# A change to a kernel

A Trainium2 kernel in Tile for eight cores. Each change is traced through the code before it is run; then its result is given, and at the end why.

## The inputs

From the reference program:

~~~python
kernel_name = 'mk_recurrent_d1_jaxref_r4_cca3bb'
~~~

The reference program's inputs, by name, type and shape, before any split over the cores:

~~~text
L0_attn_x: bfloat16 [4, 512, 512]
L0_attn_W_Q: bfloat16 [16, 512, 128]
L0_attn_W_K: bfloat16 [16, 512, 128]
L0_attn_W_V: bfloat16 [16, 512, 128]
L0_attn_W_O: bfloat16 [16, 128, 512]
L0_attn_b_Q: bfloat16 [16, 128]
L0_attn_b_K: bfloat16 [16, 128]
L0_attn_b_V: bfloat16 [16, 128]
L0_attn_b_O: bfloat16 [512]
L0_ffn_gate_w: bfloat16 [1408, 512]
L0_ffn_up_w: bfloat16 [1408, 512]
L0_ffn_down_w: bfloat16 [512, 1408]
L0_ffn_gate_s: bfloat16 [1408]
L0_ffn_up_s: bfloat16 [1408]
L0_ffn_down_s: bfloat16 [512]
~~~

## The kernel

This version passes the check below.

~~~python
import math
import concourse.bass as bass
import concourse.libnrt as libnrt
from concourse import mybir
from concourse.masks import make_identity
from concourse.replica_groups import get_dma_mask_from_physical
AF = mybir.ActivationFunctionType
ALU = mybir.AluOpType
AX = mybir.AxisListType
ET = mybir.EngineType
BF = mybir.dt.bfloat16
F32 = mybir.dt.float32
ALL = ("core_a", "core_b", "hbm")
NH = 8
NI = 176
NC_I = 11
SC = 1.0 / math.sqrt(128.0)
LO, HI = 1e-25, 1e20
def input_shard_spec():
    return {
        "L0_attn_x": (("core_a", "core_b"), None, None),
        "L0_attn_W_Q": ("hbm", None, None),
        "L0_attn_W_K": ("hbm", None, None),
        "L0_attn_W_V": ("hbm", None, None),
        "L0_attn_W_O": ("hbm", None, None),
        "L0_attn_b_Q": ("hbm", None),
        "L0_attn_b_K": ("hbm", None),
        "L0_attn_b_V": ("hbm", None),
        "L0_ffn_gate_w": (ALL, None),
        "L0_ffn_up_w": (ALL, None),
        "L0_ffn_down_w": (ALL, None),
        "L0_ffn_gate_s": (ALL,),
        "L0_ffn_up_s": (ALL,),
        "L0_ffn_down_s": (ALL,),
    }
def _target(arm, r):
    node = arm.pa.node_id
    lg = arm.logical - arm.logical % 8 + r
    pa = libnrt.PhysicalAddress.from_phys(libnrt.logical_to_physical_core_id(lg, node), node)
    return pa, get_dma_mask_from_physical(arm.pa.phys, pa.phys)
def _nbits(m):
    return bin(m).count("1")
def kernel(tc, ins, outs):
    nc = tc.nc
    I = {k[3:]: v for k, v in ins.items()}
    out = outs[0]
    x = I["attn_x"]
    with tc.sbuf_pool(name="const", bufs=1) as cp, tc.sbuf_pool(name="work", bufs=3) as wp, \
            tc.psum_pool(name="ps", bufs=2) as pp:
        x_sb = cp.tile([128, 4, 512], BF, name="x_sb")
        xm = cp.tile([128, 2, 512], BF, name="xm")
        vec = cp.tile([16, 128], BF, name="vec")
        gw = cp.tile([88, 2, 512], BF, name="gw")
        uw = cp.tile([88, 2, 512], BF, name="uw")
        raw = cp.tile([128, 2, 4, 176], BF, name="raw")
        gub = cp.tile([128, 2, 176], BF, name="gub")
        dw = cp.tile([64, 1408], BF, name="dw")
        fsc = cp.tile([64, 1], BF, name="fsc")
        fsf = cp.tile([64, 1], F32, name="fsf")
        WQ = cp.tile([128, NH, 512], BF, name="WQ")
        WK = cp.tile([128, NH, 512], BF, name="WK")
        WV = cp.tile([128, NH, 512], BF, name="WV")
        WO = cp.tile([128, NH, 512], BF, name="WO")
        bO = cp.tile([128, 512], BF, name="bO")
        mine = cp.tile([128, 2112], BF, name="mine")
        every = cp.tile([128, 8, 2112], BF, name="every")
        xn = cp.tile([128, 4, 512], BF, name="xn")
        xnT = cp.tile([128, 4, 512], BF, name="xnT")
        xnTm = cp.tile([128, 4, 256], BF, name="xnTm")
        bVb = cp.tile([128, NH, 128], BF, name="bVb")
        acc = cp.tile([128, 4, 512], F32, name="acc")
        sp = cp.tile([128, 4, 512], BF, name="sp")
        srecv = cp.tile([128, 2, 512], BF, name="srecv")
        stot = cp.tile([128, 2, 512], BF, name="stot")
        gr = cp.tile([128, 8, 2, 512], BF, name="gr")
        for t, eng in ((0, nc.sync), (3, nc.scalar), (1, nc.sync), (2, nc.sync)):
            eng.dma_start(out=x_sb[:, t, :], in_=x[0, 128 * t:128 * t + 128, :])
        for w, wname in ((gw, "ffn_gate_w"), (uw, "ffn_up_w")):
            nc.sync.dma_start(out=w[:], in_=I[wname].rearrange("(a p) d -> p a d", a=2))
        def wload(dst, name, lo, hi):
            nc.sync.dma_start(out=dst[:, lo:hi, :],
                              in_=I[name][lo:hi].rearrange("h (p c) e -> p h (c e)", p=128))
        for lo, hi in ((0, 1), (1, 2), (2, 4), (4, 6), (6, 8)):
            wload(WQ, "attn_W_Q", lo, hi)
            wload(WK, "attn_W_K", lo, hi)
            wload(WV, "attn_W_V", lo, hi)
            if lo == 0:
                for k, bname in enumerate(("attn_b_Q", "attn_b_K")):
                    nc.sync.dma_start(out=vec[8 * k:8 * k + 8, :], in_=I[bname][:, :])
                nc.sync.dma_start(out=bVb[:], in_=I["attn_b_V"].rearrange("(o h) e -> o h e", o=1).broadcast_to([128, NH, 128]))
                for k, sname in enumerate(("ffn_gate_s", "ffn_up_s")):
                    nc.sync.dma_start(out=gub[:, k, :],
                                      in_=I[sname].rearrange("(o i) -> o i", o=1).broadcast_to([128, 176]))
            if lo == 1:
                nc.sync.dma_start(out=dw[:], in_=I["ffn_down_w"][:, :])
            nc.sync.dma_start(out=WO[:, lo:hi, :], in_=I["attn_W_O"][lo:hi].rearrange("h e d -> e h d"))
        nc.sync.dma_start(out=bO[:], in_=I["attn_b_O"].rearrange("(o d) -> o d", o=1).broadcast_to([128, 512]))
        warm = cp.tile([128, 128], BF, name="warm")
        nc.vector.memset(warm[:], 0.0)
        tiny = cp.tile([128, 1], F32, name="tiny")
        nc.vector.memset(tiny[:], 1.0)
        mhalf = cp.tile([128, 1], F32, name="mhalf")
        nc.vector.memset(mhalf[:], -0.5)
        ident = cp.tile([128, 128], BF, name="ident")
        mv = cp.tile([128, 4, 2], F32, name="mv")
        rstd = cp.tile([128, 4], F32, name="rstd")
        ve = cp.tile([128, 4], F32, name="ve")
        nmean = cp.tile([128, 1], F32, name="nmean")
        bcol = cp.tile([128, 16], F32, name="bcol")
        stt = [cp.tile([128, 6], F32, name=f"st{t}") for t in range(3)]
        scr = cp.tile([128, 512], BF, name="scr")
        etiny = cp.tile([128, 2], F32, name="etiny")
        def warmup(n):
            pwm = pp.tile([128, 128], F32, name="z", bufs=1)
            for _ in range(n):
                nc.tensor.matmul(pwm[:], warm[:], warm[:], start=True, stop=True)
        def bn(t):
            nc.vector.bn_stats(stt[t][:], x_sb[:, t, :])
        def aggr(t):
            nc.vector.bn_aggr(mv[:, t, :], stt[t][:])
        def rsq(t):
            eng = nc.gpsimd if t in (1, 3) else nc.vector
            eng.tensor_scalar(out=ve[:, t:t + 1], in0=mv[:, t, 1:2], scalar1=1e-5, scalar2=None, op0=ALU.add)
            nc.gpsimd.tensor_tensor(out=rstd[:, t:t + 1], in0=ve[:, t:t + 1], in1=mhalf[:], op=ALU.pow)
        def apply(t):
            nc.vector.tensor_scalar(out=xn[:, t, :], in0=x_sb[:, t, :], scalar1=mv[:, t, 0:1],
                                    scalar2=rstd[:, t:t + 1], op0=ALU.subtract, op1=ALU.mult)
        def act_mean(t):
            nc.scalar.activation(scr[:], x_sb[:, t, :], AF.Copy, scale=1.0 / 512, accum_out=mv[:, t, 0:1])
            nc.scalar.mul(nmean[:], mv[:, t, 0:1], -1.0 / math.sqrt(512.0))
        def act_var(t):
            nc.scalar.activation(scr[:], x_sb[:, t, :], AF.Square, bias=nmean[:], scale=1.0 / math.sqrt(512.0),
                                 accum_out=mv[:, t, 1:2])
        pxs = {}
        def xtr(t):
            px = pxs[t] = (pp.tile([128, 4, 128], BF, name="pt") if t in (0, 3) else
                           pp.tile([128, 4, 128], BF, name="z", bufs=1))
            xv = xn[:, t, :].rearrange("p (d c) -> p d c", c=4)
            for c in range(4):
                nc.tensor.transpose(px[:, c, :], xv[:, :, c], ident[:])
        def xev(t, eng):
            (nc.vector.tensor_copy if eng == "v" else nc.scalar.copy)(out=xnT[:, :, 128 * t:128 * t + 128], in_=pxs[t][:])
        p0 = {}
        def proj0(t):
            lo, hi = 128 * t, 128 * t + 128
            for nm, W in (("q", WQ), ("k", WK), ("v", WV)):
                if nm not in p0:
                    p0[nm] = pp.tile([128, 512], F32, name="s", bufs=3)
                for c in range(4):
                    w, xx = W[:, 0, 128 * c:128 * c + 128], xnT[:, c, lo:hi]
                    if nm == "v":
                        w, xx = xx, w
                    nc.tensor.matmul(p0[nm][:, lo:hi], w, xx, start=c == 0, stop=c == 3)
        pgu = [pp.tile([128, 4, 256], BF, name="pj") for _ in range(2)]
        def gu_tr(k, a):
            wv = (gw, uw)[k][:, a, :].rearrange("p (d c) -> p d c", c=4)
            for c in range(4):
                nc.tensor.transpose(pgu[k][:, c, 88 * a:88 * a + 88], wv[:, :, c], ident[0:88, 0:88])
        def gu_ev(k):
            nc.scalar.copy(out=raw[:, k, :, :], in_=pgu[k][:, :, 0:176])
        def gu_scale(k):
            nc.gpsimd.tensor_tensor(out=mine[:, 704 * k:704 * k + 704].rearrange("p (c i) -> p c i", c=4),
                                    in0=raw[:, k, :, :], in1=gub[:, k, :].unsqueeze(1).broadcast_to([128, 4, 176]),
                                    op=ALU.mult)
        with tc.manual_schedule(engines={ET.PE, ET.DVE, ET.Activation, ET.Pool}):
            nc.scalar.activation(etiny[:, 0:1], tiny[:], AF.Exp)
            make_identity(nc, ident[:])
            cap = cp.tile([128, 128], BF, name="cap")
            nc.gpsimd.memset(cap[:], 3e38)
            nc.gpsimd.affine_select(out=cap[:], in_=cap[:], pattern=[[1, 128]], compare_op=ALU.is_ge, fill=0.0,
                                    base=0, channel_multiplier=-1)
            warmup(36)
            act_mean(3)
            bn(0)
            aggr(0)
            rsq(0)
            bn(1)
            aggr(1)
            rsq(1)
            apply(0)
            act_var(3)
            rsq(3)
            gu_tr(0, 0)
            xtr(0)
            bn(2)
            xev(0, "a")
            gu_tr(0, 1)
            gu_tr(1, 0)
            gu_tr(1, 1)
            apply(1)
            aggr(2)
            rsq(2)
            mask = cp.tile([128, 512], BF, name="mask")
            nc.gpsimd.memset(mask[:], 0.0)
            nc.gpsimd.affine_select(out=mask[:, 384:512], in_=mask[:, 384:512], pattern=[[-1, 128]],
                                    compare_op=ALU.is_ge, fill=1e30, base=0, channel_multiplier=1)
            pid_p = nc.gpsimd.partition_id()
            half_p = pid_p % 2
            nc.gpsimd.dma_start(out=fsc[:], in_=I["ffn_down_s"].rearrange("(p a) -> p a", a=1))
            nc.gpsimd.dma_start(out=xm[:], in_=x[0, bass.ds(half_p * 256, 256), :].rearrange("(t p) d -> p t d", p=128))
            xtr(1)
            proj0(0)
            xev(1, "a")
            apply(3)
            xtr(3)
            proj0(1)
            xev(3, "a")
            gu_ev(0)
            gu_ev(1)
            apply(2)
            xtr(2)
            pv = pp.tile([128, 16], BF, name="pt")
            nc.tensor.transpose(pv[:], vec[:], ident[0:16, 0:16])
            xev(2, "v")
            proj0(3)
            nc.vector.tensor_scalar(out=bcol[:, 0:8], in0=pv[:, 0:8], scalar1=SC, scalar2=None, op0=ALU.mult)
            nc.vector.tensor_copy(out=bcol[:, 8:16], in_=pv[:, 8:16])
            proj0(2)
        def ffn_scale():
            gu_scale(0)
            gu_scale(1)
            nc.gpsimd.tensor_copy(out=fsf[:], in_=fsc[:])
            dv = dw[:].rearrange("p (r i) -> p r i", r=8)
            for lo, hi, i0, i1 in ((0, 1024, 0, 128), (1024, 1408, 128, 176)):
                nc.gpsimd.tensor_scalar(out=ds_[:, lo:hi].rearrange("p (r i) -> p r i", r=8), in0=dv[:, :, i0:i1],
                                        scalar1=fsf[:], scalar2=None, op0=ALU.mult)
        def ffn_down():
            pw = pp.tile([128, NC_I, 64], BF, name="pt")
            for c in range(NC_I):
                nc.tensor.transpose(pw[:, c, :], ds_[:, 128 * c:128 * c + 128], ident[0:64, 0:64])
            nc.scalar.copy(out=mine[:, 1408:2112].rearrange("p (c h) -> p c h", c=NC_I), in_=pw[:])
        ds_ = cp.tile([64, 1408], BF, name="ds_")
        ffn_scale()
        with tc.collective(replica_groups=[list(range(8))], shared_outs=[every[:], srecv[:], gr[:]], sems=5) as cc:
            sW, sS, sA, sB, sC = cc.sems
            ev = every
            left = cp.tile([128, 2, 4, 384], BF, name="left")
            ones = cp.tile([128, 1], BF, name="ones")
            nc.gpsimd.memset(ones[:], 1.0)
            ri = cp.tile([128, 4 * NH], F32, name="ri")
            TOFF = (0, 512, 896, 1152)
            st_ = {h: {} for h in range(NH)}
            def proj_q(h):
                pq = pp.tile([128, 512], F32, name="pj")
                for c in range(4):
                    nc.tensor.matmul(pq[:], WQ[:, h, 128 * c:128 * c + 128], xnT[:, c, :], start=c == 0, stop=c == 3)
                return pq
            def evac_q(h, pq):
                QT = wp.tile([128, 512], BF, name="QT")
                nc.scalar.activation(QT[:], pq[:], AF.Identity, bias=bcol[:, h:h + 1], scale=SC)
                st_[h]["QT"] = QT
            def proj_k(h):
                pk = pp.tile([128, 512], F32, name="pj")
                for c in range(4):
                    nc.tensor.matmul(pk[:], WK[:, h, 128 * c:128 * c + 128], xnT[:, c, :], start=c == 0, stop=c == 3)
                evac_k(h, pk)
            def evac_k(h, pk):
                KT = wp.tile([128, 512], BF, name="KT")
                nc.scalar.activation(KT[:], pk[:], AF.Identity, bias=bcol[:, 8 + h:9 + h])
                st_[h]["KT"] = KT
            def proj_v(h):
                pvv = pp.tile([128, 4, 128], F32, name="pj")
                for t in range(4):
                    for c in range(4):
                        nc.tensor.matmul(pvv[:, t, :], xnT[:, c, 128 * t:128 * t + 128],
                                         WV[:, h, 128 * c:128 * c + 128], start=c == 0, stop=c == 3)
                evac_v(h, pvv[:])
            def evac_v(h, pvv):
                V = st_[h]["V"] = wp.tile([128, 4, 128], BF, name="V")
                nc.vector.tensor_tensor(out=V[:], in0=pvv, in1=bVb[:, h, :].unsqueeze(1).broadcast_to([128, 4, 128]), op=ALU.add)
            def scores(h, js):
                d = st_[h]
                if "PT" not in d:
                    d["PT"] = wp.tile([128, 1280], BF, name="PT", bufs=2)
                PT = d["PT"]
                o0, o1 = TOFF[js[0]], TOFF[js[-1]] + 512 - 128 * js[-1]
                ps = pp.tile([128, 512], F32, name="s", bufs=3)
                for j in js:
                    n = 512 - 128 * j
                    o = TOFF[j] - o0
                    nc.tensor.matmul(ps[:, o:o + n], d["KT"][:, 128 * j:128 * j + 128], d["QT"][:, 128 * j:512],
                                     start=True, stop=True)
                nc.scalar.activation(PT[:, o0:o1], ps[:, 0:o1 - o0], AF.Exp)
                for j in js:
                    nc.vector.tensor_tensor(out=PT[:, TOFF[j]:TOFF[j] + 128], in0=PT[:, TOFF[j]:TOFF[j] + 128],
                                            in1=cap[:], op=ALU.min)
            def sums(h):
                PT = st_[h]["PT"]
                sm = st_[h]["sm"] = wp.tile([128, 384], BF, name="sm", bufs=2)
                nc.gpsimd.tensor_tensor(out=sm[:], in0=PT[:, 128:512], in1=PT[:, 512:896], op=ALU.add)
                nc.gpsimd.tensor_tensor(out=sm[:, 128:384], in0=sm[:, 128:384], in1=PT[:, 896:1152], op=ALU.add)
                nc.gpsimd.tensor_tensor(out=sm[:, 256:384], in0=sm[:, 256:384], in1=PT[:, 1152:1280], op=ALU.add)
            def rowsum(h):
                pr = pp.tile([128, 4], F32, name="pt")
                for i in range(4):
                    src = st_[h]["sm"][:, 128 * i - 128:128 * i] if i else st_[h]["PT"][:, 0:128]
                    nc.tensor.matmul(pr[:, i:i + 1], src, ones[:], start=True, stop=True)
                nc.vector.reciprocal(ri[:, 4 * h:4 * h + 4], pr[:])
            def pvmm(h):
                d = st_[h]
                pz = pp.tile([128, 512], F32, name="z", bufs=1)
                for j in range(4):
                    n = 512 - 128 * j
                    nc.tensor.matmul(pz[:, 128 * j:512], d["V"][:, j, :], d["PT"][:, TOFF[j]:TOFF[j] + n],
                                     start=j == 0, stop=j == 3)
                d["zT"] = wp.tile([128, 512], BF, name="zT", bufs=2)
                nc.scalar.copy(out=d["zT"][:], in_=pz[:])
            def w_o(h, ts, r=None):
                for t in ts:
                    pw = pp.tile([128, 512], F32, name="pt")
                    nc.tensor.matmul(pw[:], st_[h]["zT"][:, 128 * t:128 * t + 128], WO[:, h, :], start=True, stop=True)
                    dst = (sp if h == NH - 1 else acc)[:, t, :]
                    sc = 1.0 if r is None else r[:, 4 * h + t:4 * h + t + 1]
                    if h == 0:
                        nc.vector.tensor_scalar(out=dst, in0=pw[:], scalar1=sc, scalar2=None, op0=ALU.mult)
                    else:
                        nc.vector.scalar_tensor_tensor(out=dst, in0=pw[:], scalar=sc, in1=acc[:, t, :], op0=ALU.mult, op1=ALU.add)
            def safe_attention():
                POFF = (0, 128, 384, 768)
                for h in range(NH):
                    evac_q(h, proj_q(h))
                    proj_k(h)
                    proj_v(h)
                    d = st_[h]
                    P = wp.tile([128, 1280], BF, name="P", bufs=2)
                    PT = wp.tile([128, 1280], BF, name="PT", bufs=2)
                    mn, rs, rc = (wp.tile([128, 4], F32, name=nm) for nm in ("mn", "rs", "rc"))
                    for i in range(4):
                        n = 128 * (i + 1)
                        ps = pp.tile([128, 512], F32, name="s", bufs=3)
                        nc.tensor.matmul(ps[:, :n], d["QT"][:, 128 * i:128 * i + 128], d["KT"][:, :n], start=True, stop=True)
                        nc.vector.scalar_tensor_tensor(out=ps[:, :n], in0=ps[:, :n], scalar=-1.0, in1=mask[:, 512 - n:512],
                                                       op0=ALU.mult, op1=ALU.add)
                        nc.vector.tensor_reduce(out=mn[:, i:i + 1], in_=ps[:, :n], op=ALU.min, axis=AX.X)
                        nc.scalar.activation(P[:, POFF[i]:POFF[i] + n], ps[:, :n], AF.Exp, bias=mn[:, i:i + 1], scale=-1.0,
                                             accum_out=rs[:, i:i + 1])
                    nc.vector.reciprocal(rc[:], rs[:])
                    for i in range(4):
                        n = 128 * (i + 1)
                        nc.vector.tensor_scalar(out=P[:, POFF[i]:POFF[i] + n], in0=P[:, POFF[i]:POFF[i] + n],
                                                scalar1=rc[:, i:i + 1], scalar2=None, op0=ALU.mult)
                    for js in ((0, 1), (2, 3)):
                        o0, o1 = TOFF[js[0]], TOFF[js[-1]] + 512 - 128 * js[-1]
                        pa = pp.tile([128, 1024], BF, name="pt")
                        for j in js:
                            for i in range(j, 4):
                                o = TOFF[j] - o0 + 128 * (i - j)
                                nc.tensor.transpose(pa[:, o:o + 128], P[:, POFF[i] + 128 * j:POFF[i] + 128 * j + 128], ident[:])
                        nc.vector.tensor_copy(out=PT[:, o0:o1], in_=pa[:, 0:o1 - o0])
                    d["PT"] = PT
                    pvmm(h)
                    w_o(h, range(4))
            def check_sums():
                ok = cp.tile([128, 2, 4 * NH], F32, name="ok")
                okb = cp.tile([128, 1], BF, name="okb")
                flag = cp.tile([1, 1], mybir.dt.int32, name="flag")
                nc.vector.tensor_scalar(out=ok[:, 0, :], in0=ri[:], scalar1=LO, scalar2=None, op0=ALU.is_ge)
                nc.vector.scalar_tensor_tensor(out=ok[:, 1, :], in0=ri[:], scalar=HI, in1=ok[:, 0, :], op0=ALU.is_le, op1=ALU.mult)
                nc.vector.tensor_reduce(out=okb[:], in_=ok[:, 1, :], op=ALU.min, axis=AX.X)
                pf = pp.tile([1, 1], F32, name="pt")
                nc.tensor.matmul(pf[:], okb[:], ones[:], start=True, stop=True)
                nc.vector.tensor_scalar(out=flag[:], in0=pf[:], scalar1=127.5, scalar2=None, op0=ALU.is_lt)
                return flag
            with tc.manual_schedule(engines={ET.PE, ET.DVE, ET.Activation}):
                evac_q(0, p0["q"])
                evac_k(0, p0["k"])
                evac_v(0, p0["v"][:].rearrange("p (t e) -> p t e", t=4))
                evac_q(1, proj_q(1))
                scores(0, (0,))
                scores(0, (1,))
                proj_k(1)
                scores(0, (2, 3))
                proj_v(1)
            sums(0)
            for h in range(1, NH):
                last = h == NH - 1
                scores(h, (0,))
                scores(h, (1,))
                if h > 1:
                    w_o(h - 2, (2,), ri)
                if not last:
                    evac_q(h + 1, proj_q(h + 1))
                scores(h, (2, 3))
                sums(h)
                if h > 1:
                    w_o(h - 2, (3,), ri)
                pvmm(h - 1)
                if not last:
                    proj_k(h + 1)
                rowsum(h - 1)
                if h == 2:
                    ffn_down()
                    nW = cc.remote_dma_broadcast_einops(every[:], mine[:], remote_sem=sW, repeat="R p f -> S p R f")
                w_o(h - 1, (0,), ri)
                if not last:
                    proj_v(h + 1)
                w_o(h - 1, (1,), ri)
                if h == 5:
                    cc.wait_inc(sW, nW, acquire=[every[:]])
                    nc.gpsimd.tensor_copy(out=xnTm[:], in_=xnT[:, :, bass.ds(half_p * 256, 256)])
                    for k in range(2):
                        for q in range(4):
                            o = 704 * k + 176 * q + 128
                            nc.gpsimd.tensor_copy(out=left[:, k, q, :].rearrange("p (r j) -> p r j", r=8), in_=ev[:, :, o:o + 48])
            hds = {}
            def gate_up(tt, g):
                tk = slice(128 * tt, 128 * tt + 128)
                if g == 0:
                    hds[tt] = wp.tile([128, NC_I, 128], BF, name="hd", bufs=2)
                hd = hds[tt]
                c0 = 4 * g
                cs = range(c0, min(c0 + 4, NC_I))
                w = 128 * len(cs)
                pg = pp.tile([128, 512], F32, name="s", bufs=3)
                if tt == 0:
                    pu = pp.tile([128, 512], F32, name="pj")
                else:
                    pu = pp.tile([128, 512], F32, name="pt")
                for k, pd in enumerate((pg, pu)):
                    for n, c in enumerate(cs):
                        for q in range(4):
                            wt = (ev[:, c, 704 * k + 176 * q:704 * k + 176 * q + 128] if c < 8
                                  else left[:, k, q, 128 * (c - 8):128 * (c - 7)])
                            nc.tensor.matmul(pd[:, 128 * n:128 * n + 128], wt, xnTm[:, q, tk], start=q == 0, stop=q == 3)
                sg = wp.tile([128, 512], BF, name="sg")
                nc.scalar.activation(sg[:, :w], pg[:, :w], AF.Silu)
                nc.vector.tensor_tensor(out=hd[:, c0:c0 + len(cs), :].rearrange("p c t -> p (c t)"), in0=pu[:, :w],
                                        in1=sg[:, :w], op=ALU.mult)
            def down(tt):
                pieces = ((0, 512, sA),) if tt == 0 else ((0, 256, sB), (256, 512, sC))
                for c0, c1, sem in pieces:
                    w = c1 - c0
                    pdn = pp.tile([128, 512], F32, name="pj")
                    for c in range(NC_I):
                        nc.tensor.matmul(pdn[:, :w], hds[tt][:, c, :],
                                         ev[:, c0 // 64:c1 // 64, 1408 + 64 * c:1408 + 64 * c + 64],
                                         start=c == 0, stop=c == NC_I - 1)
                    gg = wp.tile([128, 512], BF, name="gg")
                    nc.scalar.activation(gg[:, :w], pdn[:, :w], AF.Silu)
                    nc.vector.tensor_tensor(out=gg[:, :w], in0=gg[:, :w], in1=stot[:, tt, c0:c1], op=ALU.mult)
                    nc.vector.tensor_tensor(out=gr[:, 0, tt, c0:c1], in0=gg[:, :w], in1=xm[:, tt, c0:c1], op=ALU.add)
                for arm in tc.SwitchCoreId([ET.Pool, ET.SP], n=128):
                    me = arm.logical % 8
                    for c0, c1, sem in pieces:
                        if me:
                            pa, m = _target(arm, 0)
                            cc.remote_dma(gr[:, me, tt, c0:c1], gr[:, 0, tt, c0:c1], remote_sem=sem, pid=pa.pnc,
                                          routing_id=pa.rid, dma_engine_mask=m)
                        else:
                            yo = gr[:, :, tt, c0:c1]
                            tot = 0
                            for r in range(1, 8):
                                pa, _ = _target(arm, r)
                                tot += _nbits(get_dma_mask_from_physical(pa.phys, arm.pa.phys))
                            cc.wait_inc(sem, tot, acquire=[yo])
                            nc.sync.dma_start(
                                out=out.rearrange("b (s t p) d -> t p (b s) d", s=2, t=2)[tt][:, :, c0:c1], in_=yo)
            L = NH - 1
            pvmm(L)
            rowsum(L)
            w_o(L - 1, (2, 3), ri)
            nc.scalar.activation(etiny[:, 1:2], ri[:, 4 * L + 3:4 * L + 4], AF.Silu)
            flag = check_sums()
            w_o(L, (0, 1), ri)
            gate_up(0, 0)
            w_o(L, (2, 3), ri)
            engs = (ET.PE, ET.DVE, ET.Activation)
            bad = nc.values_load(flag[:], engines=engs, min_val=0, max_val=1,
                                 skip_runtime_bounds_check_because="flag is the result of a comparison")
            for arm in tc.Switch({e: bad for e in engs}, 2):
                if arm == 1:
                    safe_attention()
                gate_up(0, 1)
                gate_up(0, 2)
            spb = cp.tile([128, 2, 512], BF, name="spb")
            for arm in tc.SwitchCoreId([ET.Pool], n=128):
                me = arm.logical % 8
                pa, m = _target(arm, me ^ 1)
                oh = 1 - (me & 1)
                cc.remote_dma(srecv[:], sp[:, 2 * oh:2 * oh + 2, :], remote_sem=sS, pid=pa.pnc, routing_id=pa.rid,
                              dma_engine_mask=m)
                cc.wait_inc(sS, _nbits(m), acquire=[srecv[:]])
            for t in range(2):
                own = sp[:, bass.ds(half_p * 2 + t, 1), :].rearrange("p t d -> p (t d)")
                nc.gpsimd.tensor_tensor(out=spb[:, t, :], in0=own, in1=bO[:], op=ALU.add)
            gate_up(1, 0)
            nc.vector.tensor_tensor(out=stot[:], in0=spb[:], in1=srecv[:], op=ALU.add)
            down(0)
            gate_up(1, 1)
            gate_up(1, 2)
            down(1)
~~~

## The check

Each version is built for the chip and then run in the instruction-level simulator with its race detector on. The run must end, and the outputs must be finite and agree with the reference within bounds. A version can fail by a data race, a semaphore race, a deadlock, NaN or inf, wrong values, a read of memory that it has not written, or a refusal by the build. The simulator fills memory that was never written with NaN and refuses most reads of bytes that still belong to an earlier tile. Tile gives a tile its slot at its first write; tiles of one tag take their slots in the order in which the code first writes them, while other ready work may be reordered; a deadlock over slots is found when the kernel is built.

## Change 1, to the kernel above

~~~diff
--- before.py
+++ after.py
@@ -293,6 +293,11 @@
             def rowsum(h):
                 pr = pp.tile([128, 4], F32, name="pt")
                 for i in range(4):
+                    if "sm" not in st_[h]:
+                        for j in range(i + 1):
+                            o = TOFF[j] + 128 * (i - j)
+                            nc.tensor.matmul(pr[:, i:i + 1], st_[h]["PT"][:, o:o + 128], ones[:], start=j == 0, stop=j == i)
+                        continue
                     src = st_[h]["sm"][:, 128 * i - 128:128 * i] if i else st_[h]["PT"][:, 0:128]
                     nc.tensor.matmul(pr[:, i:i + 1], src, ones[:], start=True, stop=True)
                 nc.vector.reciprocal(ri[:, 4 * h:4 * h + 4], pr[:])
@@ -350,13 +355,14 @@
                     d["PT"] = PT
                     pvmm(h)
                     w_o(h, range(4))
-            def check_sums():
-                ok = cp.tile([128, 2, 4 * NH], F32, name="ok")
-                okb = cp.tile([128, 1], BF, name="okb")
-                flag = cp.tile([1, 1], mybir.dt.int32, name="flag")
+            ok = cp.tile([128, 2, 4 * NH], F32, name="ok")
+            okb = cp.tile([128, 1], BF, name="okb")
+            flag = cp.tile([1, 1], mybir.dt.int32, name="flag")
+            def check_a():
                 nc.vector.tensor_scalar(out=ok[:, 0, :], in0=ri[:], scalar1=LO, scalar2=None, op0=ALU.is_ge)
                 nc.vector.scalar_tensor_tensor(out=ok[:, 1, :], in0=ri[:], scalar=HI, in1=ok[:, 0, :], op0=ALU.is_le, op1=ALU.mult)
                 nc.vector.tensor_reduce(out=okb[:], in_=ok[:, 1, :], op=ALU.min, axis=AX.X)
+            def check_b():
                 pf = pp.tile([1, 1], F32, name="pt")
                 nc.tensor.matmul(pf[:], okb[:], ones[:], start=True, stop=True)
                 nc.vector.tensor_scalar(out=flag[:], in0=pf[:], scalar1=127.5, scalar2=None, op0=ALU.is_lt)
@@ -371,29 +377,24 @@
                 proj_k(1)
                 scores(0, (2, 3))
                 proj_v(1)
-            sums(0)
-            for h in range(1, NH):
-                last = h == NH - 1
+            for h in range(1, NH - 1):
                 scores(h, (0,))
                 scores(h, (1,))
                 if h > 1:
                     w_o(h - 2, (2,), ri)
-                if not last:
-                    evac_q(h + 1, proj_q(h + 1))
+                evac_q(h + 1, proj_q(h + 1))
                 scores(h, (2, 3))
                 sums(h)
                 if h > 1:
                     w_o(h - 2, (3,), ri)
                 pvmm(h - 1)
-                if not last:
-                    proj_k(h + 1)
+                proj_k(h + 1)
                 rowsum(h - 1)
                 if h == 2:
                     ffn_down()
                     nW = cc.remote_dma_broadcast_einops(every[:], mine[:], remote_sem=sW, repeat="R p f -> S p R f")
                 w_o(h - 1, (0,), ri)
-                if not last:
-                    proj_v(h + 1)
+                proj_v(h + 1)
                 w_o(h - 1, (1,), ri)
                 if h == 5:
                     cc.wait_inc(sW, nW, acquire=[every[:]])
@@ -402,30 +403,30 @@
                         for q in range(4):
                             o = 704 * k + 176 * q + 128
                             nc.gpsimd.tensor_copy(out=left[:, k, q, :].rearrange("p (r j) -> p r j", r=8), in_=ev[:, :, o:o + 48])
-            hds = {}
-            def gate_up(tt, g):
+            hds = [cp.tile([128, NC_I, 128], BF, name=f"hd{t}") for t in range(2)]
+            def gu_mm(tt, g, k):
                 tk = slice(128 * tt, 128 * tt + 128)
-                if g == 0:
-                    hds[tt] = wp.tile([128, NC_I, 128], BF, name="hd", bufs=2)
-                hd = hds[tt]
-                c0 = 4 * g
-                cs = range(c0, min(c0 + 4, NC_I))
-                w = 128 * len(cs)
-                pg = pp.tile([128, 512], F32, name="s", bufs=3)
-                if tt == 0:
-                    pu = pp.tile([128, 512], F32, name="pj")
-                else:
-                    pu = pp.tile([128, 512], F32, name="pt")
-                for k, pd in enumerate((pg, pu)):
-                    for n, c in enumerate(cs):
-                        for q in range(4):
-                            wt = (ev[:, c, 704 * k + 176 * q:704 * k + 176 * q + 128] if c < 8
-                                  else left[:, k, q, 128 * (c - 8):128 * (c - 7)])
-                            nc.tensor.matmul(pd[:, 128 * n:128 * n + 128], wt, xnTm[:, q, tk], start=q == 0, stop=q == 3)
+                cs = range(4 * g, min(4 * g + 4, NC_I))
+                pd = pp.tile([128, 512], F32, name="s", bufs=3) if k == 0 else \
+                    pp.tile([128, 512], F32, name="pj" if tt == 0 else "pt")
+                for n, c in enumerate(cs):
+                    for q in range(4):
+                        wt = (ev[:, c, 704 * k + 176 * q:704 * k + 176 * q + 128] if c < 8
+                              else left[:, k, q, 128 * (c - 8):128 * (c - 7)])
+                        nc.tensor.matmul(pd[:, 128 * n:128 * n + 128], wt, xnTm[:, q, tk], start=q == 0, stop=q == 3)
+                return pd
+            def gu_act(tt, g, pg):
+                w = 128 * min(4, NC_I - 4 * g)
                 sg = wp.tile([128, 512], BF, name="sg")
                 nc.scalar.activation(sg[:, :w], pg[:, :w], AF.Silu)
-                nc.vector.tensor_tensor(out=hd[:, c0:c0 + len(cs), :].rearrange("p c t -> p (c t)"), in0=pu[:, :w],
-                                        in1=sg[:, :w], op=ALU.mult)
+                return sg
+            def gu_mul(tt, g, pu, sg):
+                n = min(4, NC_I - 4 * g)
+                nc.vector.tensor_tensor(out=hds[tt][:, 4 * g:4 * g + n, :].rearrange("p c t -> p (c t)"), in0=pu[:, :128 * n],
+                                        in1=sg[:, :128 * n], op=ALU.mult)
+            def gate_up(tt, g):
+                pg, pu = gu_mm(tt, g, 0), gu_mm(tt, g, 1)
+                gu_mul(tt, g, pu, gu_act(tt, g, pg))
             def down(tt):
                 pieces = ((0, 512, sA),) if tt == 0 else ((0, 256, sB), (256, 512, sC))
                 for c0, c1, sem in pieces:
@@ -456,22 +457,40 @@
                             nc.sync.dma_start(
                                 out=out.rearrange("b (s t p) d -> t p (b s) d", s=2, t=2)[tt][:, :, c0:c1], in_=yo)
             L = NH - 1
-            pvmm(L)
-            rowsum(L)
-            w_o(L - 1, (2, 3), ri)
-            nc.scalar.activation(etiny[:, 1:2], ri[:, 4 * L + 3:4 * L + 4], AF.Silu)
-            flag = check_sums()
-            w_o(L, (0, 1), ri)
-            gate_up(0, 0)
-            w_o(L, (2, 3), ri)
+            with tc.manual_schedule(engines={ET.PE, ET.DVE, ET.Activation}):
+                scores(L, (0,))
+                scores(L, (1,))
+                w_o(L - 2, (2,), ri)
+                pg0 = gu_mm(0, 0, 0)
+                scores(L, (2, 3))
+                w_o(L - 2, (3,), ri)
+                pvmm(L - 1)
+                rowsum(L - 1)
+                nc.scalar.activation(etiny[:, 1:2], ri[:, 4 * L - 1:4 * L], AF.Silu)
+                pu0 = gu_mm(0, 0, 1)
+                w_o(L - 1, (0,), ri)
+                rowsum(L)
+                sg0 = gu_act(0, 0, pg0)
+                pvmm(L)
+                w_o(L - 1, (1,), ri)
+                check_a()
+                pg1 = gu_mm(0, 1, 0)
+                w_o(L - 1, (2,), ri)
+                flag = check_b()
+                w_o(L - 1, (3,), ri)
+                gu_mul(0, 0, pu0, sg0)
+                sg1 = gu_act(0, 1, pg1)
+                pu1 = gu_mm(0, 1, 1)
+                w_o(L, (0, 1, 2, 3), ri)
+                gu_mul(0, 1, pu1, sg1)
             engs = (ET.PE, ET.DVE, ET.Activation)
             bad = nc.values_load(flag[:], engines=engs, min_val=0, max_val=1,
                                  skip_runtime_bounds_check_because="flag is the result of a comparison")
             for arm in tc.Switch({e: bad for e in engs}, 2):
                 if arm == 1:
                     safe_attention()
-                gate_up(0, 1)
                 gate_up(0, 2)
+                gate_up(1, 0)
             spb = cp.tile([128, 2, 512], BF, name="spb")
             for arm in tc.SwitchCoreId([ET.Pool], n=128):
                 me = arm.logical % 8
@@ -483,9 +502,8 @@
             for t in range(2):
                 own = sp[:, bass.ds(half_p * 2 + t, 1), :].rearrange("p t d -> p (t d)")
                 nc.gpsimd.tensor_tensor(out=spb[:, t, :], in0=own, in1=bO[:], op=ALU.add)
-            gate_up(1, 0)
+            gate_up(1, 1)
             nc.vector.tensor_tensor(out=stot[:], in0=spb[:], in1=srecv[:], op=ALU.add)
             down(0)
-            gate_up(1, 1)
             gate_up(1, 2)
             down(1)
~~~

### Trace

1. Hunks in order.
 - `rowsum`: new branch for a head without `"sm"`; touches `pr` (PSUM tag "pt") and reads `PT` blocks.
 - `check_sums` is split into `check_a`/`check_b`; `ok`, `okb`, `flag` move to the outer scope (pool `cp`).
 - Main loop: `sums(0)` removed, range cut to 1..6, the `last` tests dropped.
 - `gate_up` is split into `gu_mm`, `gu_act`, `gu_mul`; `hd` (tag in `wp`, bufs=2) becomes `cp` tiles `hd0`, `hd1`.
 - Tail: a manual schedule over PE, DVE and Activation for head 7, mixed with gate/up groups (0,0) and (0,1); the Switch arms now hold (0,2) and (1,0).
 - After the Switch: `gate_up(1,1)` precedes `down(0)`.

2. `rowsum` without `sm`. Which heads? `sums` runs for h = 1..6, so heads 0 and 7 take the branch. With TOFF = (0, 512, 896, 1152), the pieces are:
 - i=0: PT[0:128].
 - i=1: 128 and 512.
 - i=2: 256, 640, 896.
 - i=3: 384, 768, 1024, 1152, the last ending at 1280, the tile width.

 The old `sm` for i=3 was PT[384:512] + PT[768:896] + PT[1024:1152] + PT[1152:1280], the same blocks. Sums now accumulate in fp32 rather than through bf16 `sm`, so they lose less.

3. Can the accumulation in `pr` lose a sum? Four groups share one bank, and the Trainium skill (PSUM) says a first matmul clears the written bits of the whole bank in its quadrants, though not the data. Column i=1 starts only after column 0 is complete, and each later column runs start to stop before the next start. No group is open when another starts, and matmuls complete in program order. The cleared bits of finished columns do no harm, because nothing adds to them again. Closed.

4. Loop coverage with the shorter range:
 - `evac_q(h + 1, ...)`, `proj_k`, `proj_v` at h=6 produce head 7.
 - `pvmm(h - 1)` and `rowsum(h - 1)` cover 0..5; the tail does 6 and 7.
 - `w_o(h - 2, (2,))` and `(3,)` cover heads 0..4; the tail does head 5 with `L - 2`.
 - `w_o(h - 1, (0,))` and `(1,)` cover 0..5; the tail does 6 in four calls and 7 in one.

 Per t, `acc` therefore receives heads in the order 5, 6, then 7 into `sp`. `ri` for head 5 comes from `rowsum(5)` at h=6. No head is missed or added twice. `last` has no remaining use.

5. PSUM tags in the tail.
 - "s", 3 slots: scores(0), scores(1), pg0, scores(2,3), pg1. The fourth takes the first slot after its Exp, the fifth takes the second after its Exp. pg0's slot is freed by `gu_act(0, 0, pg0)` before sg1 on Activation.
 - "pj", 2 slots: q7, k7, v7, pu0, pu1. pu0 follows k7's slot and pu1 follows v7's; both are evacuated by instructions traced earlier. Group (0,2) waits on `gu_mul(0, 0, pu0, sg0)`.
 - "pt", 2 slots A and B: w_o(5,2) A, w_o(5,3) B, rowsum 6 A, w_o(6,0) B, rowsum 7 A, w_o(6,1) B, w_o(6,2) A, pf B, w_o(6,3) A, then w_o(7,0..3) B, A, B, A.
 - "z", 1 slot: pz for 6, then pz for 7 after the zT copy of 6.

6. Can the fixed orders lock? DVE order after scores: w_o(5,3) add, reciprocal 6, w_o(6,0) add, reciprocal 7, w_o(6,1) add, three `check_a` ops, w_o(6,2) add, flag, w_o(6,3) add, gu_mul(0,0), four adds for head 7, gu_mul(0,1). Each "pt" tile is evacuated in the order PE fills it.

 PE `pf` needs `okb`; the `check_a` ops follow only reciprocal 7 and the w_o(6,1) add, whose matmuls PE issues before `pf`. Flag waits for `pf`, which needs B freed by the w_o(6,1) add, earlier on DVE.

 Activation order: three Exps, zT6 copy, etiny, sg0, zT7 copy, sg1. etiny waits for reciprocal 6, which waits for PE `rowsum(6)`, issued before `pu0`. PE `w_o(6,0)` waits for zT6, ahead of etiny. sg1 needs pg1, and PE reaches pg1 after `pvmm(L)`, which needs only zT6's release of pz. No back edge. `rowsum(6)` also waits for Pool's `sm`, whose inputs are head 6's `PT`, made in the loop. Closed.

7. SBUF slots.
 - PT(7) takes PT(5)'s slot, whose readers `sums(5)`, `pvmm(5)`, `rowsum(5)` come earlier.
 - zT(7) takes zT(5)'s slot, last read by `w_o(L - 2, (3,), ri)`, before `pvmm(L)` on PE.
 - `sg` has 3 slots; sg0 and sg1 are released by their `gu_mul`.
 - Space: two `hd` slots of 11*128*2 = 2816 bytes become two `cp` tiles of 2816 bytes, so there is no growth.

8. Are the early gate/up reads written? `gu_mm(0, 0, 0)` reads `ev` and `xnTm`; the h == 5 branch does `cc.wait_inc(sW, nW, acquire=[every[:]])` and the Pool copy into `xnTm`. Both are traced before the tail. g=0 and g=1 cover c = 0..7 and avoid `left`; g=2 covers c = 8..10 through `left`, filled by the same Pool branch. The etiny Silu reads column 4L-1 = 27, the last column of head 6, written by `rowsum(L - 1)` just before. `check_a` reads all 32 columns after reciprocal 7.

9. `check_b` is a closure over the kernel's `flag`, assigned before the call and reassigned to the same tile. `okb` stays bf16 with a min reduction; dtypes and operands are as before. Engine and memory are legal: DVE reads one PSUM input, `pu`, with `sg` in SBUF; Activation reads `pg` in PSUM.

10. The Switch. Both arms call `gate_up(0, 2)` and `gate_up(1, 0)`. Is `hd1` a hazard, being first written inside an arm and read after the Switch by `down(1)`? The tile is made once, outside, so both arms write the same object: each writes chunks 0..3, `gate_up(1,1)` writes 4..7, `gate_up(1,2)` writes 8..10. Whichever arm runs, all 11 chunks are written. Its tag has a slot of its own, so no other tile contends for it. How the builder carries a slot first taken in one arm into the other is not printed. PSUM tiles in the arms are consumed there.

 In arm 1, `safe_attention` rewrites `acc` and `sp` from head 0, after the tail's writes to them. `sp` is read by the remote DMA only after the Switch.

11. After the Switch: `down(0)` needs `hd0` groups 0, 1 (tail) and 2 (arms), all written. `stot` precedes `down(0)`. Semaphores sS, sA, sB, sC keep their counts and order; the Pool/SP arms keep sS, then sA, then sB and sC. Moving `gate_up(1,1)` ahead touches only PE, DVE and Activation.

12. Weighing. The fixed orders, slot chains, coverage and first writes all close. The riskiest new access is the first write of `hd1` inside the Switch; it rests on the single outer definition `hds = [cp.tile(...) for t in range(2)]` and on both arms writing the same chunks. What remains is the builder's handling of that, with slot trouble at build as the likeliest failure. The forecast is a pass.

Verdict before the run: it passes the check (chance of passing: 82 in 100).

### Result

The version passed the check.

## Why change 1 passed

A near version read memory that it had not written, or went out of bounds:

~~~text
concourse.bass_interp.WorkerFailure: Worker process crashed during simulation: 1 (exit code 1), 2 (exit code 1), 3 (exit code 1), 4 (exit code 1), 5 (exit code 1), 6 (exit code 1), 7 (exit code 1), 8 (exit code 1)
Worker 1 raised RuntimeError: Attempt to read data for sbuf tensor hd_1947 (id: 180) accessed memory that's potentially conflicting with
- hd_1112 (line 409, id: 105)
(The other workers' errors are in this exception's `raised`, and on stderr.)
~~~

From that version to this one:

~~~diff
--- before.py
+++ after.py
@@ -404,8 +404,6 @@
                             o = 704 * k + 176 * q + 128
                             nc.gpsimd.tensor_copy(out=left[:, k, q, :].rearrange("p (r j) -> p r j", r=8), in_=ev[:, :, o:o + 48])
-            hds = {}
+            hds = [cp.tile([128, NC_I, 128], BF, name=f"hd{t}") for t in range(2)]
             def gu_mm(tt, g, k):
-                if g == 0 and k == 0:
-                    hds[tt] = wp.tile([128, NC_I, 128], BF, name="hd", bufs=2)
                 tk = slice(128 * tt, 128 * tt + 128)
                 cs = range(4 * g, min(4 * g + 4, NC_I))
~~~

The riskiest place is the first write of `hd1`. `gate_up(1, 0)` now runs inside `for arm in tc.Switch(...)`, whose Python body is traced once per arm, while `gate_up(1, 1)`, `gate_up(1, 2)` and `down(1)` use `hds[1]` after the join. The line that keeps it right is `hds = [cp.tile([128, NC_I, 128], BF, name=f"hd{t}") for t in range(2)]`: both arms write chunks 0 to 3 of one tile, and groups 1 and 2 write 4 to 7 and 8 to 10.

The near version made the tile in `gu_mm` under `if g == 0 and k == 0`. Each arm then made its own `hd`, and the second trace rebound `hds[1]`. The code after the join read the second arm's tile, whichever arm ran. The normal run takes the first arm, where `arm == 1` is false, so that tile lacked its first group. The message fits: a read of `hd_1947` hit bytes conflicting with `hd_1112`, another tile of that tag. Likely `hd_1112` is the first arm's tile and the read is in `down(1)`; the message names neither.

The kernel before the change also made `hd` in `gate_up`, but there `gate_up(0, 0)` stood before the Switch and `gate_up(1, 0)` after it. The rule, that an arm's tile is not the other arm's, follows from the code and the message.

On a chip. No chip run of this version is shown, and a pass in the simulator leaves that open.

The trace in hindsight. The forecast was right. Step 10 decided it: it asked about `hd1` first written inside an arm and closed on "The tile is made once, outside, so both arms write the same object".

Step 6 has one false statement: `pvmm(L)` "needs only zT6's release of pz". Its matmuls also read `d["V"]` and `d["PT"]`; both are produced earlier in every order, so no cycle follows.

Step 10 left open how the builder carries a slot first taken in one arm; that was unprinted, and the pass settles it for this kernel. The safe-softmax arm is not shown to have been run.

To carry over. When work moves into the arms of a Switch, check that any tile written there and read after the join is made once outside the arms; a tile call inside runs once per arm and leaves the name on the last arm's tile.
